# Moving the weighted sum of the last six token tiles to the tensor engine, with its own gate, add and save path

A Trainium2 kernel in raw Bass, reviewed for correctness before it was run.

## The reference

~~~python
import numpy as np
import jax
import jax.numpy as jnp
def _softmax(x, axis=-1):
    return jax.nn.softmax(x, axis=axis)
def _gelu(x):
    return jax.nn.gelu(x, approximate=True)
def _silu(x):
    return jax.nn.silu(x)
def _sigmoid(x):
    return jax.nn.sigmoid(x)
def _layernorm(x, axis=-1, eps=1e-05):
    m = jnp.mean(x, axis=axis, keepdims=True)
    v = jnp.var(x, axis=axis, keepdims=True)
    return (x - m) / jnp.sqrt(v + eps)
def _scatter_add(tgt, idx, src, axis=0):
    return tgt.at[idx].add(src)
def _segment_sum(src, seg, n):
    return jax.ops.segment_sum(src, seg, n)
kernel_name = 'mk_adaln_d1_jaxref_r4_93bb07'
def setup_inputs(seed: int=0):
    np.random.seed(seed)
    _w = jnp.asarray
    def _L0_attn_setup():
        import jax, jax.numpy as jnp
        import numpy as np
        B, T = (4, 1024)
        D_MODEL, N_HEADS = (256, 16)
        N_SINKS, WINDOW = (4, 128)
        D_HEAD = D_MODEL // N_HEADS
        key = jax.random.key(seed)
        k1, k2, k3, k4, k5 = jax.random.split(key, 5)
        s = D_MODEL ** (-0.5)
        x = jax.random.normal(k1, (B, T, D_MODEL), dtype=jnp.float32)
        Wq = jax.random.normal(k2, (D_MODEL, D_MODEL), dtype=jnp.float32) * s
        Wk = jax.random.normal(k3, (D_MODEL, D_MODEL), dtype=jnp.float32) * s
        Wv = jax.random.normal(k4, (D_MODEL, D_MODEL), dtype=jnp.float32) * s
        Wo = jax.random.normal(k5, (D_MODEL, D_MODEL), dtype=jnp.float32) * s
        return {'x': x, 'Wq': Wq, 'Wk': Wk, 'Wv': Wv, 'Wo': Wo}
    _L0_attn_in = _L0_attn_setup()
    def _L0_ffn_setup():
        import jax, jax.numpy as jnp
        import numpy as np
        H = 256
        M = 128
        E = 16
        TOP_K = 2
        SCALE = 2.5
        NORM_TOPK = True
        B, S = (1, 256)
        def _moe(x, gate_w, w_gate, w_up, w_down, ws_gate, ws_up, ws_down):
            T = x.shape[0]
            shared = jax.nn.silu(x @ ws_gate) * (x @ ws_up) @ ws_down
            scores = jax.nn.sigmoid(x.astype(jnp.float32) @ gate_w.T.astype(jnp.float32))
            topk_w, topk_idx = jax.lax.top_k(scores, TOP_K)
            if NORM_TOPK and TOP_K > 1:
                topk_w = topk_w / (topk_w.sum(-1, keepdims=True) + 1e-20)
            topk_w = topk_w * SCALE
            route = jnp.zeros((T, E), topk_w.dtype).at[jnp.arange(T)[:, None], topk_idx].set(topk_w)
            g = jnp.einsum('th,ehm->etm', x, w_gate)
            u = jnp.einsum('th,ehm->etm', x, w_up)
            eo = jnp.einsum('etm,emh->eth', jax.nn.silu(g) * u, w_down)
            routed = jnp.einsum('te,eth->th', route.astype(x.dtype), eo)
            return routed + shared
        key = jax.random.key(seed)
        ks = jax.random.split(key, 8)
        std = 0.02
        return {'hidden_states': jax.random.normal(ks[0], (B, S, H), jnp.float32), 'gate_w': jax.random.normal(ks[1], (E, H), jnp.float32) * std, 'w_gate': jax.random.normal(ks[2], (E, H, M), jnp.float32) * std, 'w_up': jax.random.normal(ks[3], (E, H, M), jnp.float32) * std, 'w_down': jax.random.normal(ks[4], (E, M, H), jnp.float32) * std, 'ws_gate': jax.random.normal(ks[5], (H, M), jnp.float32) * std, 'ws_up': jax.random.normal(ks[6], (H, M), jnp.float32) * std, 'ws_down': jax.random.normal(ks[7], (M, H), jnp.float32) * std}
    _L0_ffn_in = _L0_ffn_setup()
    _L0_c = _w((lambda *s: np.random.randn(*s).astype(np.float32) * 0.05)(4, 256))
    _L0_wmod = _w((lambda *s: np.random.randn(*s).astype(np.float32) * 0.05)(256, 6 * 256) * 256 ** (-0.5))
    _d = {'L0_attn_x': _L0_attn_in['x'], 'L0_attn_Wq': _L0_attn_in['Wq'], 'L0_attn_Wk': _L0_attn_in['Wk'], 'L0_attn_Wv': _L0_attn_in['Wv'], 'L0_attn_Wo': _L0_attn_in['Wo'], 'L0_ffn_gate_w': _L0_ffn_in['gate_w'], 'L0_ffn_w_gate': _L0_ffn_in['w_gate'], 'L0_ffn_w_up': _L0_ffn_in['w_up'], 'L0_ffn_w_down': _L0_ffn_in['w_down'], 'L0_ffn_ws_gate': _L0_ffn_in['ws_gate'], 'L0_ffn_ws_up': _L0_ffn_in['ws_up'], 'L0_ffn_ws_down': _L0_ffn_in['ws_down'], 'L0_c': _L0_c, 'L0_wmod': _L0_wmod}
    _x0 = _d['L0_attn_x']
    _d['L0_attn_x'] = jax.random.normal(jax.random.fold_in(jax.random.key(seed), 1), (4, 1024, 256), dtype=_x0.dtype)
    del _x0
    return _d
def reference(L0_attn_x, L0_attn_Wq, L0_attn_Wk, L0_attn_Wv, L0_attn_Wo, L0_ffn_gate_w, L0_ffn_w_gate, L0_ffn_w_up, L0_ffn_w_down, L0_ffn_ws_gate, L0_ffn_ws_up, L0_ffn_ws_down, L0_c, L0_wmod):
    def _L0_attn_ref(x, Wq, Wk, Wv, Wo):
        import jax, jax.numpy as jnp
        import numpy as np
        B, T = (4, 1024)
        D_MODEL, N_HEADS = (256, 16)
        N_SINKS, WINDOW = (4, 128)
        D_HEAD = D_MODEL // N_HEADS
        b, t, d = x.shape
        def split_heads(h):
            return h.reshape(b, t, N_HEADS, D_HEAD).transpose(0, 2, 1, 3)
        q = split_heads(x @ Wq)
        k = split_heads(x @ Wk)
        v = split_heads(x @ Wv)
        sink_k, sink_v = (k[:, :, :N_SINKS], v[:, :, :N_SINKS])
        win_k = k[:, :, N_SINKS:][:, :, -WINDOW:]
        win_v = v[:, :, N_SINKS:][:, :, -WINDOW:]
        ctx_k = jnp.concatenate([sink_k, win_k], axis=2)
        ctx_v = jnp.concatenate([sink_v, win_v], axis=2)
        t_ctx = ctx_k.shape[2]
        scale = D_HEAD ** (-0.5)
        logits = jnp.einsum('bhqd,bhkd->bhqk', q, ctx_k) * scale
        rows = jnp.arange(t)[:, None]
        cols = jnp.arange(t_ctx)[None, :]
        mask = cols <= rows + (t_ctx - t)
        logits = jnp.where(mask, logits, -jnp.inf)
        w = jax.nn.softmax(logits, axis=-1)
        w = jnp.where(jnp.isnan(w), jnp.zeros_like(w), w)
        out = jnp.einsum('bhqk,bhkd->bhqd', w, ctx_v)
        out = out.transpose(0, 2, 1, 3).reshape(b, t, d)
        return out @ Wo
    def _L0_ffn_ref(hidden_states, gate_w, w_gate, w_up, w_down, ws_gate, ws_up, ws_down):
        import jax, jax.numpy as jnp
        import numpy as np
        H = 256
        M = 128
        E = 16
        TOP_K = 2
        SCALE = 2.5
        NORM_TOPK = True
        B, S = (1, 256)
        def _moe(x, gate_w, w_gate, w_up, w_down, ws_gate, ws_up, ws_down):
            T = x.shape[0]
            shared = jax.nn.silu(x @ ws_gate) * (x @ ws_up) @ ws_down
            scores = jax.nn.sigmoid(x.astype(jnp.float32) @ gate_w.T.astype(jnp.float32))
            topk_w, topk_idx = jax.lax.top_k(scores, TOP_K)
            if NORM_TOPK and TOP_K > 1:
                topk_w = topk_w / (topk_w.sum(-1, keepdims=True) + 1e-20)
            topk_w = topk_w * SCALE
            route = jnp.zeros((T, E), topk_w.dtype).at[jnp.arange(T)[:, None], topk_idx].set(topk_w)
            g = jnp.einsum('th,ehm->etm', x, w_gate)
            u = jnp.einsum('th,ehm->etm', x, w_up)
            eo = jnp.einsum('etm,emh->eth', jax.nn.silu(g) * u, w_down)
            routed = jnp.einsum('te,eth->th', route.astype(x.dtype), eo)
            return routed + shared
        b, s, h = hidden_states.shape
        x = hidden_states.reshape(-1, h)
        out = _moe(x, gate_w, w_gate, w_up, w_down, ws_gate, ws_up, ws_down)
        return out.reshape(b, s, h)
    x = L0_attn_x
    mod = (_silu(L0_c) @ L0_wmod).reshape(L0_c.shape[0], 6, 1, -1)
    sa, ca, ga, sb, cb, gb = (mod[:, 0], mod[:, 1], mod[:, 2], mod[:, 3], mod[:, 4], mod[:, 5])
    ga = (2 * (ga >= 0) - 1) * jnp.maximum(jnp.abs(ga), 0.25)
    gb = (2 * (gb >= 0) - 1) * jnp.maximum(jnp.abs(gb), 0.25)
    h = _layernorm(x, axis=-1) * (1 + ca) + sa
    x = x + ga * _L0_attn_ref(h, L0_attn_Wq, L0_attn_Wk, L0_attn_Wv, L0_attn_Wo)
    h = _layernorm(x, axis=-1) * (1 + cb) + sb
    x = x + gb * _L0_ffn_ref(h, L0_ffn_gate_w, L0_ffn_w_gate, L0_ffn_w_up, L0_ffn_w_down, L0_ffn_ws_gate, L0_ffn_ws_up, L0_ffn_ws_down)
    return x
_drawn_inputs = setup_inputs
def setup_inputs(seed=0):
    import zlib
    import numpy as np
    out = dict(_drawn_inputs(seed))
    spreads = {}
    factors = {'L0_attn_Wq': 3.3,
     'L0_attn_Wk': 3.25,
     'L0_ffn_gate_w': 8.0,
     'L0_ffn_w_gate': 8.0,
     'L0_ffn_w_up': 8.0,
     'L0_ffn_w_down': 8.0,
     'L0_ffn_ws_gate': 8.0,
     'L0_ffn_ws_up': 8.0,
     'L0_ffn_ws_down': 8.0}
    for name, (base, spread) in spreads.items():
        noise = np.random.default_rng([zlib.crc32(name.encode()), seed]).standard_normal(out[name].shape)
        drawn = base * np.exp(spread * noise) if base else spread * noise
        out[name] = jnp.asarray(drawn.astype(out[name].dtype))
    for name, factor in factors.items():
        out[name] = (out[name] * factor).astype(out[name].dtype)
    return out
~~~

## The kernel before

This version passed the check below.

Parts that the change does not touch are left out, as marked.

~~~python
from contextlib import ExitStack
import concourse.bass as bass
from concourse import mybir
ALU = mybir.AluOpType
ACT = mybir.ActivationFunctionType
AX = mybir.AxisListType
F32 = mybir.dt.float32
BF16 = mybir.dt.bfloat16
I32 = mybir.dt.int32
U32 = mybir.dt.uint32
ds = bass.ds
SP, PE = mybir.EngineType.SP, mybir.EngineType.PE
P = 128
MASKED = -1e30
EPS = 1e-5
SATURATED = 16.6355
UNROLL = 4
def bass_adaln_attention_moe(nc, x, wq, wk, wv, wo, gate_w, w_gate, w_up, w_down, ws_gate, ws_up,
                             ws_down, cond, w_mod, out):
    B, T, D = x.shape
    NE, _, M = w_gate.shape
    H, SINKS, WINDOW = 16, 4, 128
    DH = D // H
    SCALE = DH ** -0.5
    TOPK, ROUTE_SCALE = 2, 2.5
    C = D // P
    CH = H // C
    HG = H // 4
    TPB = T // P
    TILES = B * TPB
    GROUP = 4
    GPB = TPB // GROUP
    CAP = B * T // P + 1
    MAX_TILES = (B * T * TOPK - NE) // P + NE
    MAX_TILES += -MAX_TILES % UNROLL
    MIN_TILES = B * T * TOPK // P
    SURE = MIN_TILES + UNROLL
    SPARE = SURE + 2 * UNROLL - MIN_TILES
    TABLE = MAX_TILES + UNROLL
    ROWS = (NE * CAP + SPARE) * P
    NB = B * SINKS
    DA = DH + 1
    DX = D + 2
    NPAD = NE + SPARE
    HALVES = B * GPB
    SEG = HALVES * NE
    PER_HALF = GROUP * P * TOPK // P
    PART = GROUP // 2
    PARTS = HALVES + 1
    EARLY = 3 * UNROLL
    FULL_BY = 3
    EARLY_AT = HALVES - GPB
    TABLE_AT = 4
    assert ((FULL_BY + 1) * GROUP * P * TOPK - NE * (P - 1)) / P > EARLY - 1
    ROUND = 2.0 ** 23
    NR = NE + 2 * M
    assert WINDOW == P and D == 2 * P and M == P and H * SINKS == 64
    with ExitStack() as ctx:
        def sb(name, shape, dt=F32):
            return ctx.enter_context(nc.sbuf_tensor(name, shape, dt))
        def sem(name):
            return ctx.enter_context(nc.semaphore(name))
        slots = nc.dram_tensor("slots", (ROWS, DX), F32, kind="Internal").ap()
        ys = nc.dram_tensor("ys", (TOPK * B * T + NPAD * P, D), F32, kind="Internal").ap()
        mod_rows_out = nc.dram_tensor("mod_rows_out", (B, 4 * D), F32, kind="Internal").ap()
        bank = [ctx.enter_context(nc.psum_tensor(f"bank{i}", [P, 512], F32)) for i in range(8)]
# ... lines 67 to 105 left out
        GA, SB_, CB, GB = range(4)
# ... lines 107 to 118 left out
        PT_BANK = 6, 6, 4, 6, 5
        mod_bc = sb("mod_bc", [P, B * 4 * D])
        xs = sb("xs", [P, TILES * D])
        sm_stats = sb("sm_stats", [2 * NB, 6])
        sm_mv = sb("sm_mv", [2 * NB, 2])
# ... lines 124 to 148 left out
        p_flat = p_win[:].rearrange("p h n -> p (h n)")
        mod = p_flat[0:B, 0:6 * D]
        pt_sink = sb("pt_sink", [H * SINKS, P])
        pt_win = sb("pt_win", [P, H, P])
        rden = sb("rden", [P, H])
        o_n = sb("o_n", [P, H, DH])
        o_t = sb("o_t", [P, C, P])
        o_g = sb("o_g", [P, D])
        sm_q = o_n[:].rearrange("p h s -> p (h s)")[0:NB, :]
        sm_x1 = o_g[0:NB, :]
        st = sb("st", [P, TPB, 6])
        mv = sb("mv", [P, TPB, 2])
        veps = sb("veps", [P, TPB])
        rstd = sb("rstd", [P, TPB])
        less_mean = sb("less_mean", [P, TPB])
        scaled = sb("scaled", [P, TPB - 1, D])
        centred = sb("centred", [P, 2, D])
        sm_hrep = centred[:].rearrange("p a d -> p (a d)")
        sg = sb("sg", [P, UNROLL, M])
        act_sb = sb("act_sb", [P, UNROLL, M])
        act_t = sb("act_t", [P, UNROLL, P])
        logit = sb("logit", [P, TPB, NE])
        top_v = sb("top_v", [P, TPB, 8])
        top_i = sb("top_i", [P, TPB, 8], U32)
        top_if = sb("top_if", [P, GROUP, TOPK])
        hot = sb("hot", [P, TOPK, GROUP, NE])
        mask_b = sb("mask_b", [P, GROUP, NE], BF16)
        mask_sum = sb("mask_sum", [P, NE])
        counted_b = sb("counted_b", [P, HALVES + 1, NE], BF16)
        place = sb("place", [P, GROUP, NE])
        at_place = sb("at_place", [P, TOPK, GROUP, NE])
        slot_f = sb("slot_f", [P, TOPK, GROUP])
        slot_i = sb("slot_i", [P, TOPK, TPB], I32)
        val_all = sb("val_all", [P, TOPK, TILES])
        e_neg = sb("e_neg", [P, TOPK * TILES])
        score = sb("score", [P, TOPK, TILES])
        total = sb("total", [P, TILES])
        w_tok = sb("w_tok", [P, TOPK * TILES])
        tile_no = sb("tile_no", [P, 1])
        ones_row = sb("ones_row", [P, SEG])
# ... lines 189 to 199 left out
        full_end = table_mem[2][:, 0:NE + 1]
        full_sel = wmod_flat[:, 6 * P:6 * P + 2 * EARLY * NE].rearrange("p (n t e) -> p n t e", n=2, t=EARLY)
        full_sum = table_mem[5][:, 0:2 * EARLY].rearrange("p (n t) -> p n t", n=2)
        seg_sum = sb("seg_sum", [P, 2])
        seg_val = sb("seg_val", [P, 2])
# ... lines 205 to 210 left out
        first_xt = [p_flat[:, n * DX:(n + 1) * DX] for n in range(H * P // DX)]
        first_xt += [wmod_flat[:, 12 * P + n * DX:12 * P + (n + 1) * DX] for n in range(EARLY - len(first_xt))]
        def xt_tile(t):
            return first_xt[t] if t < EARLY else xt[:, t % UNROLL, :]
        def xt_loads(t):
            return max(t // UNROLL + 1, EARLY // UNROLL) * 16
        pt_flat = pt_win[:].rearrange("p h n -> p (h n)")
        y_sb = pt_flat[:, 0:UNROLL * D].rearrange("p (k d) -> p k d", d=D)
        row_i = sb("row_i", [P, SURE + UNROLL], I32)
        PAIR = 2
        PAIRS = TILES // PAIR
        AHEAD = 2 * (HALVES - 2) - 1
        got_mem = [h_flat[:, n * 1024:(n + 1) * 1024] for n in range(2)]
        got_mem += [wmod_flat[:, n * 1024:(n + 1) * 1024] for n in range(3)] + [pt_flat[:, 1024:2048]]
        RING = len(got_mem)
        got_mem = [got_mem[p % RING] for p in range(AHEAD)]
        got_mem += [w_gu[:, n * 1024:(n + 1) * 1024] for n in range(PAIRS - AHEAD)]
        got_pair = [m.rearrange("p (t n d) -> p t n d", t=PAIR, n=TOPK) for m in got_mem]
        LAG = 2 * UNROLL
        def half_loaded(h):
            started = lambda h: (h + 1) * PER_HALF + NE
            return started(h) if h >= FULL_BY else min(started(h) + EARLY, started(FULL_BY))
        def weigh_at(t):
            d, odd = divmod(t - half_loaded(0) - LAG - 2, 2)
            return d if d >= 0 and not odd and d < TILES else None
        KEEP = half_loaded(0) + 2 * LAG + UNROLL
        def first_bank(d):
            return bank[4] if d < HEAD else bank[d % 2]
        HEAD = sum(weigh_at(t) is not None for t in range(SURE))
        names = """
        ld_cond ld_wmod ld_small ld_wqk ld_wv ld_ws ld_exp pad_dmas
        const setup_ps cond_ready mod_rows mod_ready ld_wmod_rows ld_last
        col_ready mod_out mod_first mod_in sm_gate_sb
        sm_veps sm_rs sm_xnr sm_chain sm_hr sm_kqr sm_vr sm_ps sm_sub sm_exp sm_ptr
        sm_or sm_otr sm_done
        at_ch at_xn at_xnt at_h at_q at_k at_v at_qs at_ks at_vs at_log at_sub
        at_exp at_pt at_pts at_o at_on at_ot at_ots at_out at_x
        ln_ch ln_veps ln_rstd x_centred x_scaled h_cent h_ready wsd_ready
        tr_ps tr_sb gu_ps tanh_ready act_ch act_ready aps_ready act_t_sb y_ps y_added lg_ready top_ch rt_ch masks rank_ps
        rank_read slots_ready
        early_ready cnt_ps seg_ready seg_ps tb tables waited_apart e_ready part_ready both_ready gated_ready out_ready saved
        """.split()
        S = {n: sem(n) for n in names}
        COND_T, MOD_COLS, SMALL_T, MOD_GA_SB, MOD_CB_GB, SMALL_QK, SMALL_V, SMALL_GATE = range(1, 9)
        ld_x = [sem(f"ld_x{b}") for b in range(B)]
        (xt_in, ex_tr_ps, ex_ht, ex_gu_ps, ex_silu, ex_act_sb, ex_w, ex_y_ps, ex_y_sb, row_ready,
         y_out) = [
            [sem(f"{n}{k}") for k in range(UNROLL)] for n in """
            xt_in ex_tr_ps ex_ht ex_gu_ps ex_silu ex_act_sb ex_w ex_y_ps ex_y_sb row_ready
            y_out""".split()]
        scattered = [sem(f"scattered{j}") for j in range(0, TPB, 2)]
        got_in = [sem(f"got_in{r}") for r in range(RING)]
        got_late = sem("got_late")
        def got_sem(p):
            if p < AHEAD:
                return got_in[p % RING], 16 * PAIR * (p // RING + 1)
            if p == AHEAD:
                return got_late, 16 * PAIR
            return ld_x[p - AHEAD - 1], 32 + 16 * PAIR
        def got(d, n):
            return got_pair[d // PAIR][:, d % PAIR, n, :]
        def xcols(t):
            return xs[:, ds(t * D, D)]
        def part_no(half, lo=0):
            return half + (half == HALVES - 1 and lo > 0)
        def mbc(b, kind, n=1):
            return mod_bc[:, ds(b * (4 * D) + kind * D, n * D)]
        class Chain:
            def __init__(self, eng, s, i=0, per=0, at=0):
# ... lines 280 to 285 left out
        def wait_apart(eng, s, value):
            eng.wait_ge(s, value)
            if not isinstance(value, int):
                eng.sem_inc(S["waited_apart"], 1)
        def row_col(t):
            return t if t < SURE else SURE + t % UNROLL
        def pad_rows(j):
            return pads[:, 2 * j:2 * j + DX]
        def pad_experts(eng, engine, first):
            rows = nc.values_load_multi_w_load_instructions(
# ... lines 296 to 310 left out
        def _(sp):
# ... lines 312 to 314 left out
            sp.dma_start(sm_in[NB:2 * NB, :], x[:, T - P - SINKS:T - P, :]).then_inc(S["ld_small"], 16)
            sp.dma_start(xcols(TPB - 1), x[0, T - P:T, :]).then_inc(S["ld_last"], 16)
            sp.dma_start(wq_sb[:], chunks(wq)).then_inc(S["ld_wqk"], 16)
            sp.dma_start(wk_sb[:], chunks(wk)).then_inc(S["ld_wqk"], 16)
# ... lines 319 to 354 left out
            for s in range(SPARE):
                r = (NE * CAP + s) * P
                sp.dma_start(slots[r:r + P, :], pad_rows(NE + s)).then_inc(S["pad_dmas"], 16)
            def load(row, k, t=SURE):
                sp.dma_start(xt_tile(t) if t < EARLY else xt[:, k, :], slots[ds(row, P), :]).then_inc(xt_in[k], 16)
            sp.wait_ge(S["early_ready"], 1)
            sp.wait_ge(S["at_pt"], B * (HG + 1))
            for s in scattered:
                sp.wait_ge(s, 2 * 16 * TOPK * (FULL_BY + 1) // GPB)
            for t in range(EARLY):
                if t % UNROLL == 0:
                    rows = table(SP, TABLE + t, UNROLL, ROWS - P)
                load(rows[t % UNROLL], t % UNROLL, t)
            sp.wait_ge(S["tables"], 1)
            pad_experts(sp, SP, 0)
            pad_experts(sp, SP, NE // 2)
            sp.wait_ge(S["tables"], 2)
            def load_rows(d):
                p, i = divmod(d, PAIR)
                if RING <= p < AHEAD:
                    sp.wait_ge(S["out_ready"], (p - RING + 1) * PAIR)
                sp.dma_start(got_pair[p][:, i], ys[d * TOPK * P:(d + 1) * TOPK * P, :]
                             .rearrange("(p n) d -> p n d", n=TOPK)).then_inc(got_sem(p)[0], 16)
            def save(t, n):
                sp.wait_ge(S["out_ready"], t + n)
                b, j = divmod(t, TPB)
                sp.dma_start(out[b, j * P:(j + n) * P, :].rearrange("(t p) d -> p t d", p=P),
                             xs[:, t * D:(t + n) * D].rearrange("p (t d) -> p t d", d=D)).then_inc(S["saved"], 16)
            def half_done(h):
                for k in range(UNROLL):
                    sp.wait_ge(y_out[k], half_loaded(h) // UNROLL * 16)
            loaded = kept = 0
            for t in range(EARLY, SURE):
                k, n = t % UNROLL, t // UNROLL
                if k == 0:
                    rows = table(SP, TABLE + t, UNROLL, ROWS - P)
                if t == EARLY:
                    sp.wait_ge(S["pad_dmas"], 16 * (SPARE + NE))
                    for s in scattered:
                        sp.wait_ge(s, 2 * 16 * TOPK * B)
                used = n if t >= EARLY + UNROLL else 1
                sp.wait_ge(ex_tr_ps[k], used)
                sp.wait_ge(row_ready[k], used)
                load(rows[k], k)
                if weigh_at(t + 1) is not None:
                    if loaded % GROUP == 0:
                        half_done(loaded // GROUP)
                    load_rows(loaded)
                    loaded += 1
                if t >= KEEP and (t - KEEP) % 2 == 0:
                    save(kept, 1)
                    kept += 1
                if t == SURE - UNROLL:
                    last4, fours = tile_count(sp)
            with sp.Fori(SURE // UNROLL, fours) as u:
                rows = table(SP, u * UNROLL + TABLE, UNROLL, ROWS - P)
                for k in range(UNROLL):
                    wait_apart(sp, ex_tr_ps[k], u)
                    wait_apart(sp, row_ready[k], u)
                    load(rows[k], k)
            for d in range(loaded, AHEAD * PAIR):
                if d % GROUP == 0:
                    half_done(d // GROUP)
# ... lines 418 to 428 left out
            for t in range(TILES - GROUP, TILES):
                save(t, 1)
            sp.wait_ge(S["saved"], 16 * (kept + (TILES - GROUP - kept) // PAIR + GROUP))
        @block.gpsimd
        def _(pool):
# ... lines 434 to 496 left out
            def scatter(j):
                for k in range(TOPK):
                    pool.indirect_dma_start(
                        out=slots, out_offset=bass.IndirectOffsetOnAxis(ap=slot_i[:, k, j:j + 1], axis=0),
                        in_=h_sb[:, j, :], in_offset=None).then_inc(scattered[j // 2], 16)
            def scale(b, j):
                pool.wait_ge(S["x_centred"], scale_no(b, j) + 1)
                pool.tensor_tensor(scaled[:, j, :], scaled[:, j, :], mbc(b, CB), ALU.mult).then_inc(S["x_scaled"], 1)
            rsqrt(0, 0)
            pool.wait_ge(S["ld_ws"], 48)
# ... lines 507 to 509 left out
            for b in range(B):
# ... lines 511 to 517 left out
                if b > 0:
                    scatter(GROUP + 1)
                    pool.wait_ge(S["y_ps"], b * TPB)
                pool.tensor_tensor(wsd_gated[:], wsd_sb[:], mbc(b, GB), ALU.mult).then_inc(S["wsd_ready"], 1)
                if b > 0:
                    scatter(GROUP + 2)
# ... lines 524 to 528 left out
                if b == 0:
                    rsqrt(b, 3)
                scale(b, 6)
                pool.wait_ge(S["slots_ready"], b * GPB + 1)
                scatter(0)
# ... lines 534 to 537 left out
                if b + 1 < B:
                    if b == 0:
                        pool.wait_ge(S["mod_in"], 16 * (B - 1))
                    scale(b + 1, 0)
                    scale(b + 1, 1)
                scatter(2)
                scatter(3)
            for part in range(HALVES - 1, PARTS):
                pool.wait_ge(S["slots_ready"], part + 1)
                for i in range(PART):
                    scatter(GROUP + (part - HALVES + 1) * PART + i)
            def put(col, k):
                pool.indirect_dma_start(out=ys, out_offset=bass.IndirectOffsetOnAxis(ap=row_i[:, col:col + 1], axis=0),
                                        in_=y_sb[:, k, :], in_offset=None).then_inc(y_out[k], 16)
            def add_out(d):
                pool.wait_ge(S["gated_ready"], d + 1)
                pool.tensor_tensor(xcols(d), xcols(d), got(d, 0), ALU.add).then_inc(S["out_ready"], 1)
            for t in range(SURE):
                pool.wait_ge(row_ready[t % UNROLL], t // UNROLL + 1)
                pool.wait_ge(ex_y_sb[t % UNROLL], t // UNROLL + 1)
                put(row_col(t), t % UNROLL)
                d = weigh_at(t - 2)
                if d is not None:
                    add_out(d)
                if t == SURE - UNROLL:
                    last4, fours = tile_count(pool)
            with pool.Fori(SURE // UNROLL, fours) as u:
                n = pool.snap(u + 1)
                for k in range(UNROLL):
                    wait_apart(pool, row_ready[k], n)
                    wait_apart(pool, ex_y_sb[k], n)
                    put(row_col(SURE + k), k)
            for d in range(sum(weigh_at(t - 2) is not None for t in range(SURE)), TILES):
                add_out(d)
        @block.scalar
        def _(act):
            copy = lambda o, i: act.activation(o, i, ACT.Copy)
            for cols, s in ((slice(0, 2 * D), "ld_wmod"), (slice(2 * D, 6 * D), "ld_wmod_rows")):
                act.dma_start(wmod_sb[:, :, cols], w_mod[:, cols].rearrange("(c p) n -> p c n", p=P)).then_inc(S[s], 16)
            act.dma_start(sm_q, x[:, T - P - SINKS:T - P, :]).then_inc(S["ld_small"], 16)
            act.wait_ge(S["ld_cond"], 16)
            act.activation(cond_act[:], cond_in[:], ACT.Silu).then_inc(S["cond_ready"], 1)
            act.wait_ge(S["setup_ps"], COND_T)
            copy(cond_t[:].rearrange("p c b -> p (c b)"), bank[0][:, 0:C * B]).then_inc(S["cond_ready"], 1)
            act.wait_ge(S["const"], 3)
            act.activation(silu_first[:], minus_half[0:1, 0:1], ACT.Exp)
            for n, done in ((1, MOD_GA_SB), (2, MOD_CB_GB)):
                act.wait_ge(S["setup_ps"], done)
                copy(mod[:, n * 2 * D:(n + 1) * 2 * D], bank[4 + n][0:B, :]).then_inc(S["mod_rows"], 1)
            def small_probs():
                act.wait_ge(S["sm_ps"], 2)
# ... lines 589 to 592 left out
            def tanh(b, j):
                act.wait_ge(S["gu_ps"], b * TPB + j)
                act.activation(sg[:, (j - 1) % UNROLL, :], bank[1][:, NE:NE + M], ACT.Tanh, scale=0.5)\
                    .then_inc(S["tanh_ready"], 1)
            def act_copy(b, j):
# ... lines 598 to 602 left out
            def at_exp(b, g):
                act.wait_ge(S["at_sub"], b * (HG + 1) + g + 1)
                if g == HG:
                    act.activation(p_sink[:], p_sink[:], ACT.Exp).then_inc(S["at_exp"], 1)
                    return
                for i in range(4):
                    h = 4 * g + i
                    last = act.activation(p_win[:, h, :], bank[4 + g % 2][:, i * P:(i + 1) * P], ACT.Exp, scale=SCALE,
                                          bias=less_max[:, h:h + 1])
                last.then_inc(S["at_exp"], 1)
# ... lines 613 to 647 left out
            act.wait_ge(S["sm_sub"], 1)
            act.activation(sm_p[:], sm_p[:], ACT.Exp, scale=SCALE).then_inc(S["sm_exp"], 1)
            for b in range(B):
                if b > 0:
# ... lines 652 to 714 left out
            def ex_y(k, n, stored):
                act.wait_ge(ex_y_ps[k], n)
                if stored is not None:
                    act.wait_ge(y_out[k], stored * 16)
                copy(y_sb[:, k, :], bank[6 + k % 2][:, 0:D]).then_inc(ex_y_sb[k], 1)
# ... lines 720 to 722 left out
            def weigh(d):
                act.wait_ge(*got_sem(d // PAIR))
                if d > 0:
                    act.wait_ge(S["both_ready"], d if d < HEAD else d - 1)
                act.activation(first_bank(d)[:, 0:D], got(d, 0), ACT.Copy, scale=w_tok[:, d:d + 1])\
                    .then_inc(S["part_ready"], 1)
            ex_h(0, 1)
            act.wait_ge(S["tables"], 1)
            act.activation(e_neg[:], val_all[:].rearrange("p k t -> p (k t)"), ACT.Exp, scale=-1.0)\
                .then_inc(S["e_ready"], 1)
            act.activation(silu_first[:], ones_row[0:1, 0:1], ACT.Silu)
            for t in range(SURE):
                k, n = t % UNROLL, t // UNROLL + 1
                if t < SURE - 1:
                    ex_h((k + 1) % UNROLL, n if k < UNROLL - 1 else n + 1)
                ex_s(k, n)
                if t >= 1:
                    ex_y((t - 1) % UNROLL, (t - 1) // UNROLL + 1, (t - 1) // UNROLL if t > UNROLL else None)
                d = weigh_at(t)
                if d is not None:
                    weigh(d)
                if t == SURE - UNROLL:
                    last4, fours = tile_count(act)
            with act.Fori(SURE // UNROLL, fours) as u:
                n = act.snap(u + 1)
                ex_h(0, n)
                for k in range(UNROLL):
                    if k < UNROLL - 1:
                        ex_h(k + 1, n)
                    ex_s(k, n)
                    ex_y((k - 1) % UNROLL, n if k >= 1 else u, u if k >= 1 else u - 1)
            ex_y(UNROLL - 1, fours, last4)
            for k in (UNROLL - 2, UNROLL - 1):
                wait_apart(act, ex_ht[k], fours)
            for d in range(HEAD, TILES):
                weigh(d)
        @block.tensor
        def _(pe):
            mm = nc.tensor.matmul
            def transpose(o, i):
                n = i.shape[0]
                return nc.tensor.transpose(o, i, ident[0:n, 0:n])
            def at_tr(b):
                pe.wait_ge(S["at_xn"], b + 1)
                for k in range(C):
                    last = transpose(bank[7][:, k * P:(k + 1) * P], at_xn_sb[:, k * P:(k + 1) * P])
                last.then_inc(S["at_xnt"], 1)
            def at_qkv(b):
                pe.wait_ge(S["at_h"], b * C + C)
                for w, c, o, s in ((wk_sb, 0, bank[5][:, 0:P], "at_k"), (wq_sb, 0, bank[4][:, 0:P], None),
                                   (wq_sb, 1, bank[4][:, P:2 * P], None), (wk_sb, 1, bank[4][:, 2 * P:3 * P], "at_q")):
                    for k in range(C):
                        last = mm(o, w[:, k, c * P:(c + 1) * P], at_ht[:, k, :], start=(k == 0), stop=(k == C - 1))
                    if s:
                        last.then_inc(S[s], 1)
                for k in range(C):
                    last = mm(bank[6][:, 0:D], at_ht[:, k, :], wv_sb[:, k, :], start=(k == 0), stop=(k == C - 1))
                last.then_inc(S["at_v"], 1)
            pe.wait_ge(S["const"], 2)
# ... lines 782 to 787 left out
            for s in range(2 * C):
                for k in range(C):
                    last = mm(bank[2][:, s * B:(s + 1) * B], wmod_sb[:, k, s * P:(s + 1) * P], cond_t[:, k, :],
                              start=(k == 0), stop=(k == C - 1))
            last.then_inc(S["setup_ps"], 1)
# ... lines 793 to 797 left out
            for n in (1, 2):
                for k in range(C):
                    last = mm(bank[4 + n][0:B, :], cond_t[:, k, :], wmod_sb[:, k, n * 2 * D:(n + 1) * 2 * D],
                              start=(k == 0), stop=(k == C - 1))
                last.then_inc(S["setup_ps"], 1)
# ... lines 803 to 1031 left out
            def ex_tr(k, n, t=None):
                pe.wait_ge(xt_in[k], n * 16 if t is None else xt_loads(t))
                x = xt[:, k, :] if t is None else xt_tile(t)
                for c in range(C):
# ... lines 1036 to 1049 left out
            down(B, 1, part=HALVES)
            pe.wait_ge(S["lg_ready"], TILES)
            pe.wait_ge(S["act_t_sb"], TILES)
            pe.wait_ge(S["ld_exp"], 16 * (2 * C + 1))
            def ex_gu(k, n):
                pe.wait_ge(ex_ht[k], n)
                pe.wait_ge(ex_w[k], n)
                for half in range(2):
                    for c in range(C):
                        last = mm(bank[2 + k % 2][:, half * P:(half + 1) * P],
                                  w_now[:, k % 2, c, half * M:(half + 1) * M],
                                  ht[:, k, c, :], start=(c == 0), stop=(c == C - 1))
                last.then_inc(ex_gu_ps[k], 1)
            def ex_dn(k, e, n, twice=True):
                pe.wait_ge(ex_act_sb[k], n)
                if twice:
                    pe.wait_ge(ex_y_sb[(k - 2) % UNROLL], n if k >= 2 else n - 1)
                mm(bank[6 + k % 2][:, 0:D], act_t[:, k, :], w_dn[:, ds(e, D)], start=True, stop=True)\
                    .then_inc(ex_y_ps[k], 1)
            for t in range(SURE):
                k, n = t % UNROLL, t // UNROLL + 1
                if t < SURE - 1:
                    ex_tr((k + 1) % UNROLL, None, t + 1)
                if t == 1:
                    pe.wait_ge(S["y_added"], TILES)
                ex_gu(k, n)
                if t == 0:
                    down(B, 2)
                if t == TABLE_AT:
                    pe.wait_ge(S["seg_ready"], 1)
                    mm(bank[4][:, 0:2 * P], ones_b[:], seg_diag[:].rearrange("p n t -> p (n t)"), start=True, stop=True)\
                        .then_inc(S["seg_ps"], 1)
                if t >= 1:
                    ex_dn((k - 1) % UNROLL, e[(k - 1) % UNROLL], n if k >= 1 else n - 1, t >= 3)
                if t == EARLY:
                    pe.wait_ge(S["tables"], 2)
                if k == 0 and t > 0:
                    e = table(PE, t, UNROLL, (NE - 1) * 2 * M)
                if t == SURE - UNROLL:
                    last4, fours = tile_count(pe)
            with pe.Fori(SURE // UNROLL, fours) as u:
                e = table(PE, u * UNROLL - 1, UNROLL + 1, (NE - 1) * 2 * M)
                n = pe.snap(u + 1)
                ex_tr(0, n)
                ex_dn(UNROLL - 1, e[0], u)
                for k in range(UNROLL):
                    if k < UNROLL - 1:
                        ex_tr(k + 1, n)
                    ex_gu(k, n)
                    if k >= 1:
                        ex_dn(k - 1, e[k], n)
            e = table(PE, last4 * UNROLL + UNROLL - 1, 1, (NE - 1) * 2 * M)
            ex_dn(UNROLL - 1, e[0], fours)
        @block.vector
        def _(dve):
            v = nc.vector
            ls = bank[7][:, 0:H * SINKS].rearrange("q (h k) -> q h k", h=H)
            lws = [bank[4 + g % 2][:].rearrange("q (h k) -> q h k", h=4) for g in range(HG)]
            def at_norm(b, at):
                at.done(v.bn_stats(at_stats[:], xcols(b * TPB + TPB - 1)), alone=True)
                at.done(v.bn_aggr(at_mv[:], at_stats[:]))
                v.tensor_scalar(at_rs[:, 0:1], at_mv[:, 1:2], EPS, None, ALU.add).then_inc(S["ln_veps"], 1)
            def at_xn(b):
                dve.wait_ge(S["ln_rstd"], norm_no(b, "a"))
                v.tensor_scalar(at_xn_sb[:], xcols(b * TPB + TPB - 1), at_mv[:, 0:1], at_rs[:, 1:2], ALU.subtract,
                                ALU.mult).then_inc(S["at_xn"], 1)
            def at_modulate(b):
                dve.wait_ge(S["at_xnt"], b + 1)
                for k in range(C):
                    v.tensor_scalar(at_ht[:, k, :], bank[7][:, k * P:(k + 1) * P],
                                    mod_col[:, ds(b + (C + k) * B, 1)], mod_col[:, ds(b + k * B, 1)],
                                    ALU.mult, ALU.add).then_inc(S["at_h"], 1)
# ... lines 1122 to 1151 left out
            def norm_stats(b, n, ln):
                r = range(TPB)[normed(b, n)]
                for j in r:
                    v.bn_stats(st[:, j, :], xcols(b * TPB + j)).then_inc(S["ln_ch"], 1)
                    ln.n += 1
                dve.wait_ge(S["ln_ch"], ln.n)
# ... lines 1158 to 1167 left out
            def h_tile(b, j, first):
# ... lines 1169 to 1172 left out
                if not first:
                    dve.wait_ge(scattered[j // 2], b * (2 * 16 * TOPK))
                if j == TPB - 1:
                    wait_apart(dve, S["h_cent"], b + 1)
                else:
                    dve.wait_ge(S["x_scaled"], scale_no(b, j) + 1)
                v.scalar_tensor_tensor(h_sb[:, j, 0:D], scaled[:, j, :] if j < TPB - 1 else centred[:, 0, :],
                                       rstd[:, j:j + 1], mbc(b, SB_), ALU.mult, ALU.add).then_inc(S["h_ready"], 1)
            def activation(b, j):
                k = (j - 1) % TPB
# ... lines 1183 to 1199 left out
            def chosen(half, lo=0, hi=GROUP):
# ... lines 1201 to 1212 left out
                for col, src in ((D, token2[:, ds(first, n)]), (D + 1, top_if[:, lo:hi, 0])):
                    v.tensor_copy(h_sb[:, r, col], src).then_inc(S["rt_ch"], 1)
                    rt.n += 1
                v.tensor_copy(val_all[:, :, ds(first, n)], top_v[:, r, 0:TOPK].rearrange("p t k -> p k t"))\
# ... lines 1217 to 1327 left out
            def early_table(step):
# ... lines 1329 to 1338 left out
                else:
# ... lines 1340 to 1344 left out
                    tb.done(v.tensor_reduce(full_sum, full_sel, AX.X, ALU.add))
                    v.tensor_copy(tile_e[:, 0:EARLY], full_sum[:, 0]).then_inc(S["tb"], 1)
                    tb.n += 1
                    v.tensor_scalar(tab[:, 0:EARLY], full_sum[0:1, 0], NE - 1.0, 2.0 * M, ALU.min, ALU.mult)\
# ... lines 1349 to 1402 left out
            DVEE = mybir.EngineType.DVE
# ... lines 1404 to 1512 left out
            def ex_act(k, n):
                dve.wait_ge(ex_silu[k], n)
                v.tensor_tensor(act_t[:, k, :], bank[2 + k % 2][:, P:2 * P], sg[:, k, :], ALU.mult)\
                    .then_inc(ex_act_sb[k], 1)
            def rows(t, col, k, n):
                dve.wait_ge(xt_in[k], xt_loads(t) if isinstance(t, int) else n * 16)
                x = xt_tile(t) if isinstance(t, int) else xt[:, k, :]
                v.scalar_tensor_tensor(row_i[:, col:col + 1], x[:, D + 1:DX], tile_e[:, ds(t, 1)], x[:, D:D + 1],
                                       ALU.not_equal, ALU.add).then_inc(row_ready[k], 1)
            def both(d):
                dve.wait_ge(S["part_ready"], d + 1)
                v.scalar_tensor_tensor(bank[5][:, d % 2 * D:(d % 2 + 1) * D], got(d, 1), w_tok[:, d + TILES:d + TILES + 1],
                                       first_bank(d)[:, 0:D], ALU.mult, ALU.add).then_inc(S["both_ready"], 1)
            def gated(d):
                dve.wait_ge(S["both_ready"], d + 1)
                v.tensor_tensor(got(d, 0), bank[5][:, d % 2 * D:(d % 2 + 1) * D], mbc(d // TPB, GB), ALU.mult)\
                    .then_inc(S["gated_ready"], 1)
            def loop_rows(u, k, n):
                wait_apart(dve, y_out[k], u * 16)
                rows(u * UNROLL + k, row_col(SURE + k), k, n)
            expert_table(0)
            add_y(B, 1)
            expert_table(1)
            add_y(B, 2)
            for t in range(SURE):
                k, n = t % UNROLL, t // UNROLL + 1
                rows(t, row_col(t), k, n)
                ex_act(k, n)
                if t == EARLY - 2:
                    dve.wait_ge(S["tables"], 2)
                if k == 2:
                    e = table(DVEE, t + 2, UNROLL, (NE - 1) * 2 * M)
                ex_weights((k + 2) % UNROLL, e[(k + 2) % UNROLL], n)
                if weigh_at(t) is not None:
                    both(weigh_at(t))
                if weigh_at(t - 1) is not None:
                    gated(weigh_at(t - 1))
                if t < 2:
                    expert_table(2 + t)
                if t == TABLE_AT or t == TABLE_AT + 1:
                    expert_table(4 + t - TABLE_AT)
                if t == EARLY + 2:
                    token_weights()
                if t == SURE - UNROLL:
                    last4, fours = tile_count(dve)
            with dve.Fori(SURE // UNROLL, fours) as u:
                e = table(DVEE, u * UNROLL + 2, UNROLL, (NE - 1) * 2 * M)
                n = dve.snap(u + 1)
                for k in range(UNROLL):
                    ex_act(k, n)
                    ex_weights((k + 2) % UNROLL, e[k], n)
                    if k > 0:
                        loop_rows(u, k - 1, n)
                loop_rows(u, UNROLL - 1, n)
            for d in range(HEAD, TILES):
                both(d)
                gated(d)
N_CONST = 32
RT_CH = 9
RT_PAIR = 7
AFTER_COUNTED = 2
_INS = ["L0_attn_x", "L0_attn_Wq", "L0_attn_Wk", "L0_attn_Wv", "L0_attn_Wo", "L0_ffn_gate_w", "L0_ffn_w_gate",
        "L0_ffn_w_up", "L0_ffn_w_down", "L0_ffn_ws_gate", "L0_ffn_ws_up", "L0_ffn_ws_down", "L0_c", "L0_wmod"]
_OUTS = [((4, 1024, 256), "float32")]
def kernel(**inputs):
    import numpy as _np
    import concourse.bacc as _bacc
    from concourse import mybir as _mybir
    from concourse.bass_utils import run_bass_kernel_spmd as _run
    nc = _bacc.Bacc("TRN2", target_bir_lowering=False, num_devices=1)
    arrays, args = {}, []
    for name in _INS:
        a = _np.ascontiguousarray(inputs[name])
        arrays[f"in_{name}_dram"] = a
        args.append(nc.dram_tensor(f"in_{name}_dram", a.shape, _mybir.dt.from_np(a.dtype), kind="ExternalInput").ap())
    for i, (shape, dtype) in enumerate(_OUTS):
        dt = _mybir.dt.from_np(_np.dtype(dtype))
        args.append(nc.dram_tensor(f"out_{i}_dram", shape, dt, kind="ExternalOutput").ap())
    bass_adaln_attention_moe(nc, *args)
    r = _run(nc, [arrays], core_ids=[0])
    got = tuple(r.results[0][f"out_{i}_dram"] for i in range(len(_OUTS)))
    return got[0]
~~~

## The change

The tail after the expert loop weighs, gates and adds each token tile through ScalarE, VectorE and GpSimd in turn. For the last six tiles the two routing weights now become diagonal matrices, which ScalarE builds during the expert loop in the idle `scaled` buffer. TensorE then forms both weighted terms and their sum as two accumulating matmuls into banks 2 to 4. VectorE gates and adds those tiles itself, which shortens the tail.

~~~diff
--- before.py
+++ after.py
@@ -163,8 +163,9 @@
         less_mean = sb("less_mean", [P, TPB])
         scaled = sb("scaled", [P, TPB - 1, D])
         centred = sb("centred", [P, 2, D])
         sm_hrep = centred[:].rearrange("p a d -> p (a d)")
+        diag_mem = scaled[:].rearrange("p j d -> p (j d)")
         sg = sb("sg", [P, UNROLL, M])
         act_sb = sb("act_sb", [P, UNROLL, M])
         act_t = sb("act_t", [P, UNROLL, P])
         logit = sb("logit", [P, TPB, NE])
@@ -236,8 +237,18 @@
         KEEP = half_loaded(0) + 2 * LAG + UNROLL
         def first_bank(d):
             return bank[4] if d < HEAD else bank[d % 2]
         HEAD = sum(weigh_at(t) is not None for t in range(SURE))
+        LAST = 6
+        LAST_AT = TILES - LAST
+        LAST_BANKS = 3
+        def diagonal_at(t):
+            i = t - EARLY - 3 * UNROLL
+            return divmod(i, TOPK) if 0 <= i < LAST * TOPK else None
+        def diagonal(i, n):
+            return diag_mem[:, (i * TOPK + n) * P:(i * TOPK + n + 1) * P]
+        def last_bank(i):
+            return bank[2 + i % LAST_BANKS][:, 0:D]
         names = """
         ld_cond ld_wmod ld_small ld_wqk ld_wv ld_ws ld_exp pad_dmas
         const setup_ps cond_ready mod_rows mod_ready ld_wmod_rows ld_last
         col_ready mod_out mod_first mod_in sm_gate_sb
@@ -248,8 +259,9 @@
         ln_ch ln_veps ln_rstd x_centred x_scaled h_cent h_ready wsd_ready
         tr_ps tr_sb gu_ps tanh_ready act_ch act_ready aps_ready act_t_sb y_ps y_added lg_ready top_ch rt_ch masks rank_ps
         rank_read slots_ready
         early_ready cnt_ps seg_ready seg_ps tb tables waited_apart e_ready part_ready both_ready gated_ready out_ready saved
+        diag_ready last_sum last_gated last_out
         """.split()
         S = {n: sem(n) for n in names}
         COND_T, MOD_COLS, SMALL_T, MOD_GA_SB, MOD_CB_GB, SMALL_QK, SMALL_V, SMALL_GATE = range(1, 9)
         ld_x = [sem(f"ld_x{b}") for b in range(B)]
@@ -375,9 +387,12 @@
                     sp.wait_ge(S["out_ready"], (p - RING + 1) * PAIR)
                 sp.dma_start(got_pair[p][:, i], ys[d * TOPK * P:(d + 1) * TOPK * P, :]
                              .rearrange("(p n) d -> p n d", n=TOPK)).then_inc(got_sem(p)[0], 16)
             def save(t, n):
-                sp.wait_ge(S["out_ready"], t + n)
+                if t + n > LAST_AT:
+                    sp.wait_ge(S["last_out"], t + n - LAST_AT)
+                else:
+                    sp.wait_ge(S["out_ready"], t + n)
                 b, j = divmod(t, TPB)
                 sp.dma_start(out[b, j * P:(j + n) * P, :].rearrange("(t p) d -> p t d", p=P),
                              xs[:, t * D:(t + n) * D].rearrange("p (t d) -> p t d", d=D)).then_inc(S["saved"], 16)
             def half_done(h):
@@ -566,9 +581,9 @@
                 for k in range(UNROLL):
                     wait_apart(pool, row_ready[k], n)
                     wait_apart(pool, ex_y_sb[k], n)
                     put(row_col(SURE + k), k)
-            for d in range(sum(weigh_at(t - 2) is not None for t in range(SURE)), TILES):
+            for d in range(sum(weigh_at(t - 2) is not None for t in range(SURE)), LAST_AT):
                 add_out(d)
         @block.scalar
         def _(act):
             copy = lambda o, i: act.activation(o, i, ACT.Copy)
@@ -740,8 +755,13 @@
                     ex_y((t - 1) % UNROLL, (t - 1) // UNROLL + 1, (t - 1) // UNROLL if t > UNROLL else None)
                 d = weigh_at(t)
                 if d is not None:
                     weigh(d)
+                if diagonal_at(t) is not None:
+                    i, c = diagonal_at(t)
+                    col = c * TILES + LAST_AT + i
+                    act.activation(diagonal(i, c), ident[:], ACT.Copy, scale=w_tok[:, col:col + 1])\
+                        .then_inc(S["diag_ready"], 1)
                 if t == SURE - UNROLL:
                     last4, fours = tile_count(act)
             with act.Fori(SURE // UNROLL, fours) as u:
                 n = act.snap(u + 1)
@@ -753,9 +773,9 @@
                     ex_y((k - 1) % UNROLL, n if k >= 1 else u, u if k >= 1 else u - 1)
             ex_y(UNROLL - 1, fours, last4)
             for k in (UNROLL - 2, UNROLL - 1):
                 wait_apart(act, ex_ht[k], fours)
-            for d in range(HEAD, TILES):
+            for d in range(HEAD, LAST_AT):
                 weigh(d)
         @block.tensor
         def _(pe):
             mm = nc.tensor.matmul
@@ -1099,8 +1119,17 @@
                     if k >= 1:
                         ex_dn(k - 1, e[k], n)
             e = table(PE, last4 * UNROLL + UNROLL - 1, 1, (NE - 1) * 2 * M)
             ex_dn(UNROLL - 1, e[0], fours)
+            pe.wait_ge(S["diag_ready"], LAST * TOPK)
+            pe.wait_ge(S["both_ready"], HEAD)
+            for i in range(LAST):
+                pe.wait_ge(*got_sem((LAST_AT + i) // PAIR))
+                if i >= LAST_BANKS:
+                    pe.wait_ge(S["last_gated"], i - LAST_BANKS + 1)
+                for n in range(TOPK):
+                    last = mm(last_bank(i), diagonal(i, n), got(LAST_AT + i, n), start=(n == 0), stop=(n == TOPK - 1))
+                last.then_inc(S["last_sum"], 1)
         @block.vector
         def _(dve):
             v = nc.vector
             ls = bank[7][:, 0:H * SINKS].rearrange("q (h k) -> q h k", h=H)
@@ -1563,11 +1592,24 @@
                     ex_weights((k + 2) % UNROLL, e[k], n)
                     if k > 0:
                         loop_rows(u, k - 1, n)
                 loop_rows(u, UNROLL - 1, n)
-            for d in range(HEAD, TILES):
+            for d in range(HEAD, LAST_AT):
                 both(d)
                 gated(d)
+            def last_gate(i):
+                d = LAST_AT + i
+                dve.wait_ge(S["last_sum"], i + 1)
+                v.tensor_tensor(got(d, 0), last_bank(i), mbc(d // TPB, GB), ALU.mult).then_inc(S["last_gated"], 1)
+            def last_add(i):
+                d = LAST_AT + i
+                dve.wait_ge(S["last_gated"], i + 1)
+                v.tensor_tensor(xcols(d), xcols(d), got(d, 0), ALU.add).then_inc(S["last_out"], 1)
+            last_gate(0)
+            for i in range(1, LAST):
+                last_gate(i)
+                last_add(i - 1)
+            last_add(LAST - 1)
 N_CONST = 32
 RT_CH = 9
 RT_PAIR = 7
 AFTER_COUNTED = 2
~~~

## The check

The check is the build for the chip, then a run in the instruction-level simulator with its race detector on. The run must end, and the outputs must be finite and agree with the reference within bounds. The ways it can end:

A. it passes
B. a data race: two accesses to the same memory (SBUF, PSUM or DRAM) that nothing orders, a PSUM bank conflict among them
C. a semaphore race: a wait that different increments can meet, or an increment or clear that is not ordered with a wait and can change what the wait sees
D. deadlock or hang: instructions wait on each other for ever, whether the build finds the cycle, the simulator stops, or the run times out
E. NaN or inf turns up in an output or on the way
F. wrong values: finite, but they differ from the reference by more than the check allows
G. a read of memory that was never written or still holds another tile's data, or an access out of bounds
H. the build refuses the kernel: no space, an operand or instruction that the hardware rules do not allow, or a check of the builder such as low-precision accumulation
I. the chip stops the program with an error

## The review, before the run

Constants: TILES=32, UNROLL=4, EARLY=12, SURE=68, AHEAD=11, RING=6. `weigh_at` gives d=0..10 at t=46..66, so HEAD=11. LAST_AT=26, and the last tiles are pairs 13, 14 and 15.

**Diagonals in `scaled`.** Twelve blocks of 128 columns need 1536 of 7*256=1792. ScalarE writes them at t=24..35, one per trip, which gives 12 increments for `pe.wait_ge(S["diag_ready"], LAST * TOPK)`. The last known reader of `scaled` is VectorE's `h_tile` for batch 3. ScalarE is behind that through `tables` and the scatter, load and transpose chain. This is safe if no omitted line aliases `scaled` for the expert phase.

**`w_tok`.** No wait names it. VectorE writes it in `token_weights()` at t=14. ScalarE's `ex_s` at t=24 needs PE's `ex_gu(0, 7)`, which waits for `ex_w[0]` to reach 7. VectorE reaches 7 at its t=22, after t=14. The old `weigh(0)` relied on the same kind of chain. Columns `c * TILES + LAST_AT + i` run 26..31 and 58..63, matching `d` and `d + TILES`.

**`ident`.** PE still uses it for transposes, and ScalarE passed `const` at 3.

**Banks 2 and 3.** They held `ex_gu` results. Readers are ScalarE `ex_s`, then VectorE `ex_act`, which increments `ex_act_sb`. PE waited for that in `ex_dn(2)` and in the final `ex_dn(UNROLL - 1, e[0], fours)`, so both are free.

**Bank 4.** It is `first_bank(d)` for d<11. `pe.wait_ge(S["both_ready"], HEAD)` covers the read in `both(10)`. For d=11..25 ScalarE uses banks 0 and 1, and VectorE writes bank 5. These are disjoint from banks 2 to 4, so the per-bank collision rule in the Trainium skill's PSUM page is kept.

**Reuse of the three banks.** Tile i≥3 waits for `last_gated` ≥ i-2, which is the gate that read the same bank. Each bank holds one open group, with `start` on n=0 and `stop` on n=1.

**Gathered rows.** Pairs 13..15 wait on `ld_x[1..3]` at 64, which is 32 for x plus two loads of 16. A partial set cannot reach 64. `last_gate` overwrites `got(d, 0)` only after `last_sum`, which the second matmul increments, so both reads are over.

**Output.** `last_add` waits on `last_gated` ≥ i+1 and is the only late writer of `xcols(26..31)`. GpSimd stops at d=25, so `out_ready` ends at 26. `save(24, 2)` needs exactly 26. `save(26, 2)` needs `last_out` 2, and `save(31, 1)` needs 6. No saved pair straddles 26. Ring loads need at most `out_ready` 10. The `saved` total is unchanged.

**Deadlock.** PE needs VectorE's `last_gate(0)` only for i=3. VectorE reaches it after d=25, which needs ScalarE and pair 12 but no later PE work. `last_add(1)` now follows `last_gate(2)`, so saving 26 and 27 needs pair 14 loaded. That could form a cycle only if the omitted SP lines save that pair before loading the rest.

**Operands.** The gate has one PSUM input, within the VectorE limit on the same page. The matmul is fp32, K=128 and N=256, and fits one bank. `diag.T` equals the diagonal, so it gives w0*y0+w1*y1. Off-diagonal zeros meet finite rows, and fp32 rounding is small. Batch `d // TPB` is 3 for all six. Four added semaphores bring the count to about 156, and no SBUF is added.

The least trusted place is `diag_mem = scaled[...]`, because its safety rests on no late alias in the omitted definitions. Next is the order of loads and saves in the omitted SP tail.

A 88%, B 4%, C 1%, D 3%, E 1%, F 1%, G 1%, H 1%, I 0%.

Forecast: A

## The result

The version passed the check. It also gave the right result on a Trainium2 chip.

## An earlier try

An earlier version of this change failed with a data race:

~~~text
PsumBankConflict: PSUM bank conflict (core 0): DVE READ(bank2) and the earlier PE WRITE(bank2) both use PSUM bank 2, partitions 0-31, and nothing orders them: the earlier instruction is PE instruction #1036 and engine DVE is only synchronized with PE instructions through #1034. Two engines may not access one 2048-byte PSUM bank within the same 32-partition quadrant at the same time, reads included and whether or not their bytes overlap (here partitions 0-127 on PE and 0-127 on DVE): the bank is one single-ported RAM per partition and the hardware does not arbitrate. On trn2 the NEFF runs to completion and NRT reports TRAINIUM_NC_ERROR_TYPE_PSUM_COLLISION (NRT_EXEC_COMPLETED_WITH_ERR, code 1004), a colliding read can return corrupted data and a colliding Activation or DVE write is mostly dropped; measured for every pairing of a PE write, an Activation read or write and a DVE read or write in one block, clean across quadrants and across banks. Order the two with a semaphore wait, or put them on different banks. (neuron-cc's scheduler fences such pairs, in a pass concourse does not run; Tile serializes the accesses to each PSUM bank.)
[cut]
~~~

From that version to this one:

~~~diff
--- before.py
+++ after.py
@@ -234,25 +234,26 @@
         def weigh_at(t):
             d, odd = divmod(t - half_loaded(0) - LAG - 2, 2)
             return d if d >= 0 and not odd and d < TILES else None
         KEEP = half_loaded(0) + 2 * LAG + UNROLL
         def first_bank(d):
             return bank[4] if d < HEAD else bank[d % 2]
         HEAD = sum(weigh_at(t) is not None for t in range(SURE))
         LAST = 6
         LAST_AT = TILES - LAST
+        LAST_BANKS = 3
         def diagonal_at(t):
             i = t - EARLY - 3 * UNROLL
             return divmod(i, TOPK) if 0 <= i < LAST * TOPK else None
         def diagonal(i, n):
             return diag_mem[:, (i * TOPK + n) * P:(i * TOPK + n + 1) * P]
         def last_bank(i):
-            return bank[2 + i // 2][:, i % 2 * D:(i % 2 + 1) * D]
+            return bank[2 + i % LAST_BANKS][:, 0:D]
         names = """
         ld_cond ld_wmod ld_small ld_wqk ld_wv ld_ws ld_exp pad_dmas
         const setup_ps cond_ready mod_rows mod_ready ld_wmod_rows ld_last
         col_ready mod_out mod_first mod_in sm_gate_sb
         sm_veps sm_rs sm_xnr sm_chain sm_hr sm_kqr sm_vr sm_ps sm_sub sm_exp sm_ptr
         sm_or sm_otr sm_done
         at_ch at_xn at_xnt at_h at_q at_k at_v at_qs at_ks at_vs at_log at_sub
         at_exp at_pt at_pts at_o at_on at_ot at_ots at_out at_x
         ln_ch ln_veps ln_rstd x_centred x_scaled h_cent h_ready wsd_ready
@@ -1117,18 +1118,20 @@
                     ex_gu(k, n)
                     if k >= 1:
                         ex_dn(k - 1, e[k], n)
             e = table(PE, last4 * UNROLL + UNROLL - 1, 1, (NE - 1) * 2 * M)
             ex_dn(UNROLL - 1, e[0], fours)
             pe.wait_ge(S["diag_ready"], LAST * TOPK)
             pe.wait_ge(S["both_ready"], HEAD)
             for i in range(LAST):
                 pe.wait_ge(*got_sem((LAST_AT + i) // PAIR))
+                if i >= LAST_BANKS:
+                    pe.wait_ge(S["last_gated"], i - LAST_BANKS + 1)
                 for n in range(TOPK):
                     last = mm(last_bank(i), diagonal(i, n), got(LAST_AT + i, n), start=(n == 0), stop=(n == TOPK - 1))
                 last.then_inc(S["last_sum"], 1)
         @block.vector
         def _(dve):
             v = nc.vector
             ls = bank[7][:, 0:H * SINKS].rearrange("q (h k) -> q h k", h=H)
             lws = [bank[4 + g % 2][:].rearrange("q (h k) -> q h k", h=4) for g in range(HG)]
             def at_norm(b, at):
~~~

## Which parts matter

Each of these was run through the same check:

- the change without its part at lines 379 to 379 (from `sp.wait_ge(S["out_ready"], t + n)`) of the kernel before: deadlocked ("DeadlockException: Deadlock detected! / simulate(): machine quiescent with 5 timeline(s) still parked — deadlock: /   core 0 I-1036: parked on SemWait { wait: SyncWait { sync_type: semaphore, id: 191, ant_name: Some("out_ready"), wait_mode: sem_ge_imm, wait_value: Some(28), wait_reg: None }, receive_overhead_ns: 0 }")
- the change without its part at lines 570 to 744 (from `for d in range(sum(weigh_at(t - 2) is not None for t in range(SURE)), `) of the kernel before: deadlocked ("DeadlockException: Deadlock detected! / simulate(): machine quiescent with 23 timeline(s) still parked — deadlock: /   core 0 I-1036: parked on SemWait { wait: SyncWait { sync_type: semaphore, id: 196, ant_name: Some("last_out"), wait_mode: sem_ge_imm, wait_value: Some(2), wait_reg: None }, receive_overhead_ns: 0 }")
- the change without its part at lines 1103 to 1570 (from `@block.vector`) of the kernel before: deadlocked ("DeadlockException: Deadlock detected! / simulate(): machine quiescent with 17 timeline(s) still parked — deadlock: /   core 0 I-1036: parked on SemWait { wait: SyncWait { sync_type: semaphore, id: 196, ant_name: Some("last_out"), wait_mode: sem_ge_imm, wait_value: Some(2), wait_reg: None }, receive_overhead_ns: 0 }")

## Why

The riskiest place is the hand-over of banks 2 to 4 from TensorE to VectorE, and the earlier try decides it. There `last_bank` returned `bank[2 + i // 2][:, i % 2 * D:(i % 2 + 1) * D]`, so tiles 0 and 1 lay in two halves of bank 2. VectorE's `last_gate(0)` waits only for `last_sum` at 1, which the second matmul of tile 0 raises. Nothing held back tile 1's matmuls in the same bank during that read. The tool reported exactly this kind of pair on bank 2, a PE write and a DVE read. Disjoint columns did not help, because the message counts the bank, "whether or not their bytes overlap".

This version gives each tile a whole bank, `bank[2 + i % LAST_BANKS][:, 0:D]`. Tiles 0, 1 and 2 take banks 2, 3 and 4. Tile 3 comes back to bank 2 and first waits for `last_gated` at 3 - 3 + 1 = 1, the gate that read tile 0. Tiles 4 and 5 wait for 2 and 3 in the same way. Rotation without this wait would leave tile 3's write unordered with the gate of tile 0; that was not run. In the printed lines the wait closes no cycle: `last_gate(j)` waits for `last_sum` at j + 1, which TensorE raises before it reaches tile j + 3, and the `both` and `gated` loop before the gates waits for none of these TensorE sums.

Bank 4 also has an older user, `first_bank(d)` for d below HEAD = 11. `pe.wait_ge(S["both_ready"], HEAD)` holds TensorE until `both(10)` has read it. ScalarE then uses banks 0 and 1 for d = 11 to 25, and VectorE writes bank 5. That order does not rest on this wait alone: the final `ex_dn(UNROLL - 1, e[0], fours)` waits for an `ex_act_sb` count that VectorE raises at t = 67 or later, after `both(10)` at t = 66 in its program order. A run without the `both_ready` wait was not made.

The counts agree across engines. GpSimd, ScalarE and the old VectorE loop all stop at `LAST_AT` = 26, and `save` changes semaphore above 26. By the code, `kept` is 12 before the loop over pairs; that loop is left out, but by the final `saved` total the pairs run from 12 to 27, and none straddles 26. With the old wait in `save`, the run deadlocked with `out_ready` parked at 28: the waiter is `save(26, 2)` on SP, and GpSimd's last `add_out(25)` leaves the count at 26.

Without the part at lines 570 to 744, SP parked on `last_out` at 2. The code gives the chain. SP waits in `save(26, 2)`; VectorE's `last_add` would raise `last_out`, but its `last_gate(0)` waits for `last_sum`; TensorE stands before that at `diag_ready` 12, which ScalarE no longer raises. Without the part at lines 1103 to 1570, SP parked on the same value, because no engine then raises `last_out`. The tool text as printed gives only that one wait in each of these runs, without its engine, so SP and the rest of each chain are read from the code.

The diagonals reuse `scaled`. They are written at t = 24 to 35. Rows from t = 12 on are loaded only after SP has waited for `scattered` at `2 * 16 * TOPK * B`, so every `h_sb` tile made from `scaled` was finished long before. Building them before the last `h_tile` read of `scaled` would have endangered the normalised rows; not run.

`got(d, 0)` is overwritten only after `last_sum` i + 1, which follows both reads of that tile. The gathered rows wait for `ld_x` at 32 + 32 = 64.

The evidence does not settle which of TensorE's new waits are indispensable. The fix changed the bank layout and added the wait together, and the `both_ready` and `diag_ready` waits were never removed alone. `w_tok` is ordered only through a chain of other semaphores, whose lines are partly left out.

## On a chip

The version gave the right result on a Trainium2 chip, as reported with the check, so no failure is left to explain. What a pass leaves open is other inputs, since routing sets the number of dynamic expert trips, and other timings; for the hand-over of banks 2 to 4, the printed waits give an order that does not depend on timing. The Trainium skill, "PSUM — Partial Sum Buffer", says colliding accesses are not arbitrated and can return wrong data near the edge of an overlap even without the error, so one right run would not by itself have cleared an unordered pair.

## The review in hindsight

The forecast was right. The step that decided it is "Tile i≥3 waits for `last_gated` ≥ i-2, which is the gate that read the same bank." It counts banks by whole bank, not by columns, and that is where the earlier try failed.

The count "GpSimd stops at d=25, so `out_ready` ends at 26" was borne out as well: with the old wait left in `save`, the run parked on `out_ready` at 28.

The review called `diag_mem = scaled[...]` the least trusted place. The bank hand-over had the narrower margin, as the earlier try shows. For `scaled` the review had already named the scatter, load and transpose chain; the printed line behind it is SP's wait for all `scattered` counts before loading t ≥ 12, which puts every use of `scaled` by `h_tile` before t = 24. The concern about a late alias in lines left out was fair. So was the concern that `last_add(1)` needs pair 14 loaded; the pass shows that the SP order does not close that cycle.

## What to carry to other kernels

When matmul results are handed to another engine tile by tile, count PSUM by whole bank within each 32-partition quadrant: two tiles in two halves of one bank that share a quadrant need a wait that orders the read of the first and the write of the second. When banks rotate, check that the producer waits for the reader of the tile one full rotation back. When the tail of a loop moves to another engine, change every loop bound and every semaphore wait that counted the old tail; each of the three left-out parts here ended in a deadlock.
